# Shared-expert output accumulated straight into the residual rows on the Vector engine, with its output bias added earlier on GpSimd

A Trainium2 kernel in raw Bass, reviewed for correctness before it was run.

## The reference

~~~python
import numpy as np
import jax
import jax.numpy as jnp
def _softmax(x, axis=-1):
    return jax.nn.softmax(x, axis=axis)
def _gelu(x):
    return jax.nn.gelu(x, approximate=True)
def _silu(x):
    return jax.nn.silu(x)
def _sigmoid(x):
    return jax.nn.sigmoid(x)
def _layernorm(x, axis=-1, eps=1e-05):
    m = jnp.mean(x, axis=axis, keepdims=True)
    v = jnp.var(x, axis=axis, keepdims=True)
    return (x - m) / jnp.sqrt(v + eps)
def _scatter_add(tgt, idx, src, axis=0):
    return tgt.at[idx].add(src)
def _segment_sum(src, seg, n):
    return jax.ops.segment_sum(src, seg, n)
kernel_name = 'mk_decoder_preln_d1_seqx_r4_5ba5f8'
def setup_inputs(seed: int=0):
    np.random.seed(seed)
    _w = jnp.asarray
    def _rec_inputs():
        import jax
        import jax.numpy as jnp
        _rk = jax.random.key(seed)
        x = -0.0003929 + 0.9999 * jax.random.normal(jax.random.fold_in(_rk, 1), (4, 1024, 256), jnp.float32)
        _lenS = 1024 - jax.random.randint(jax.random.fold_in(_rk, 7), (4,), 0, max(1, 1024 // 4) + 1, jnp.int32)
        _lenS2 = 77 - jax.random.randint(jax.random.fold_in(_rk, 8), (4,), 0, max(1, 77 // 4) + 1, jnp.int32)
        _ctx_1024P = jax.random.normal(jax.random.fold_in(_rk, 11), (4, 16, 256), jnp.float32)
        _ctx_1024c = jax.random.dirichlet(jax.random.fold_in(_rk, 511), 0.3 * jnp.ones((16,), jnp.float32), (4, 77))
        _ctx_1024t = jnp.einsum('bsk,bkd->bsd', _ctx_1024c, _ctx_1024P)
        _ctx_1024t = _ctx_1024t * jax.lax.rsqrt(jnp.mean(jnp.square(_ctx_1024t)) + 1e-12) * 0.953939
        ctx_1024 = 2.81802e-05 + 1.00001 * (_ctx_1024t + 0.3 * jax.random.normal(jax.random.fold_in(_rk, 611), (4, 77, 256), jnp.float32))
        return (x, ctx_1024)
    x, ctx_1024 = _rec_inputs()
    def _L0_attn_setup():
        import jax, jax.numpy as jnp
        import numpy as np
        B, S, H, HS, BLK = (4, 1024, 16, 256, 64)
        D = HS // H
        key = jax.random.key(seed)
        ks = jax.random.split(key, 7)
        s = np.float32(1.0 / np.sqrt(HS))
        return {'hidden_states': jax.random.normal(ks[0], (B, S, HS), jnp.float32), 'Wq': jax.random.normal(ks[1], (HS, HS), jnp.float32) * s, 'bq': jax.random.normal(ks[2], (HS,), jnp.float32) * s, 'Wk': jax.random.normal(ks[3], (HS, HS), jnp.float32) * s, 'bk': jax.random.normal(ks[4], (HS,), jnp.float32) * s, 'Wv': jax.random.normal(ks[5], (HS, HS), jnp.float32) * s, 'bv': jax.random.normal(ks[6], (HS,), jnp.float32) * s}
    _L0_attn_all = _L0_attn_setup()
    _L0_attn_in = {k: v for k, v in _L0_attn_all.items() if k in ('Wq', 'bq', 'Wk', 'bk', 'Wv', 'bv')}
    del _L0_attn_all
    def _L0_xattn_setup():
        import jax, jax.numpy as jnp
        import numpy as np
        B, L, D = (8, 512, 256)
        key = jax.random.key(seed)
        ks = jax.random.split(key, 9)
        scale = 1.0 / np.sqrt(D)
        return {'query_source': jax.random.normal(ks[0], (B, L, D), dtype=jnp.float32), 'key_source': jax.random.normal(ks[1], (B, L, D), dtype=jnp.float32), 'value_source': jax.random.normal(ks[2], (B, L, D), dtype=jnp.float32), 'Wq': jax.random.normal(ks[3], (D, D), dtype=jnp.float32) * scale, 'bq': jnp.zeros((D,), dtype=jnp.float32), 'Wk': jax.random.normal(ks[4], (D, D), dtype=jnp.float32) * scale, 'bk': jnp.zeros((D,), dtype=jnp.float32), 'Wv': jax.random.normal(ks[5], (D, D), dtype=jnp.float32) * scale, 'bv': jnp.zeros((D,), dtype=jnp.float32)}
    _L0_xattn_all = _L0_xattn_setup()
    _L0_xattn_in = {k: v for k, v in _L0_xattn_all.items() if k in ('Wq', 'bq', 'Wk', 'bk', 'Wv', 'bv')}
    del _L0_xattn_all
    def _L0_ffn_setup():
        import jax, jax.numpy as jnp
        import numpy as np
        from jax import lax
        D_MODEL = 256
        INTER = 256
        N_EXPERTS = 8
        TOP_K = 2
        ROUTE_SCALE = 1.0
        B, S = (2, 1024)
        key = jax.random.key(seed)
        ks = jax.random.split(key, 16)
        sc_d = 1.0 / np.sqrt(D_MODEL)
        sc_f = 1.0 / np.sqrt(INTER)
        inp = {'x': jax.random.normal(ks[0], (B, S, D_MODEL), dtype=jnp.float32), 'gate_w': jax.random.normal(ks[1], (N_EXPERTS, D_MODEL), dtype=jnp.float32) * sc_d, 'w1': jax.random.normal(ks[2], (N_EXPERTS, D_MODEL, INTER), dtype=jnp.float32) * sc_d, 'b1': jnp.zeros((N_EXPERTS, INTER), dtype=jnp.float32), 'w2': jax.random.normal(ks[3], (N_EXPERTS, INTER, D_MODEL), dtype=jnp.float32) * sc_f, 'b2': jnp.zeros((N_EXPERTS, D_MODEL), dtype=jnp.float32), 'w3': jax.random.normal(ks[4], (N_EXPERTS, D_MODEL, INTER), dtype=jnp.float32) * sc_d, 'b3': jnp.zeros((N_EXPERTS, INTER), dtype=jnp.float32), 'sw1': jax.random.normal(ks[5], (D_MODEL, INTER), dtype=jnp.float32) * sc_d, 'sb1': jnp.zeros((INTER,), dtype=jnp.float32), 'sw2': jax.random.normal(ks[6], (INTER, D_MODEL), dtype=jnp.float32) * sc_f, 'sb2': jnp.zeros((D_MODEL,), dtype=jnp.float32), 'sw3': jax.random.normal(ks[7], (D_MODEL, INTER), dtype=jnp.float32) * sc_d, 'sb3': jnp.zeros((INTER,), dtype=jnp.float32)}
        return inp
    _L0_ffn_all = _L0_ffn_setup()
    _L0_ffn_in = {k: v for k, v in _L0_ffn_all.items() if k in ('gate_w', 'w1', 'b1', 'w2', 'b2', 'w3', 'b3', 'sw1', 'sb1', 'sw2', 'sb2', 'sw3', 'sb3')}
    del _L0_ffn_all
    return {'x': x, 'ctx_1024': ctx_1024, 'L0_attn_Wq': _L0_attn_in['Wq'], 'L0_attn_bq': _L0_attn_in['bq'], 'L0_attn_Wk': _L0_attn_in['Wk'], 'L0_attn_bk': _L0_attn_in['bk'], 'L0_attn_Wv': _L0_attn_in['Wv'], 'L0_attn_bv': _L0_attn_in['bv'], 'L0_xattn_Wq': _L0_xattn_in['Wq'], 'L0_xattn_bq': _L0_xattn_in['bq'], 'L0_xattn_Wk': _L0_xattn_in['Wk'], 'L0_xattn_bk': _L0_xattn_in['bk'], 'L0_xattn_Wv': _L0_xattn_in['Wv'], 'L0_xattn_bv': _L0_xattn_in['bv'], 'L0_ffn_gate_w': _L0_ffn_in['gate_w'], 'L0_ffn_w1': _L0_ffn_in['w1'], 'L0_ffn_b1': _L0_ffn_in['b1'], 'L0_ffn_w2': _L0_ffn_in['w2'], 'L0_ffn_b2': _L0_ffn_in['b2'], 'L0_ffn_w3': _L0_ffn_in['w3'], 'L0_ffn_b3': _L0_ffn_in['b3'], 'L0_ffn_sw1': _L0_ffn_in['sw1'], 'L0_ffn_sb1': _L0_ffn_in['sb1'], 'L0_ffn_sw2': _L0_ffn_in['sw2'], 'L0_ffn_sb2': _L0_ffn_in['sb2'], 'L0_ffn_sw3': _L0_ffn_in['sw3'], 'L0_ffn_sb3': _L0_ffn_in['sb3']}
def reference(x, ctx_1024, L0_attn_Wq, L0_attn_bq, L0_attn_Wk, L0_attn_bk, L0_attn_Wv, L0_attn_bv, L0_xattn_Wq, L0_xattn_bq, L0_xattn_Wk, L0_xattn_bk, L0_xattn_Wv, L0_xattn_bv, L0_ffn_gate_w, L0_ffn_w1, L0_ffn_b1, L0_ffn_w2, L0_ffn_b2, L0_ffn_w3, L0_ffn_b3, L0_ffn_sw1, L0_ffn_sb1, L0_ffn_sw2, L0_ffn_sb2, L0_ffn_sw3, L0_ffn_sb3):
    import jax
    import jax.numpy as jnp
    def _L0_attn_ref(hidden_states, Wq, bq, Wk, bk, Wv, bv):
        import jax, jax.numpy as jnp
        import numpy as np
        B, S, H, HS, BLK = (4, 1024, 16, 256, 64)
        D = HS // H
        b, m, _ = hidden_states.shape
        h, d, wm = (H, D, BLK)
        wn = wm
        nb = m // wm
        scale = np.float32(1.0 / np.sqrt(d))
        def heads(x):
            return x.reshape(b, m, h, d).transpose(0, 2, 1, 3)
        q = heads(hidden_states @ Wq.T + bq)
        k = heads(hidden_states @ Wk.T + bk)
        v = heads(hidden_states @ Wv.T + bv)
        qb = q.reshape(b, h, nb, wm, d)
        kb = k.reshape(b, h, nb, wn, d)
        vb = v.reshape(b, h, nb, wn, d)
        def attend(qx, kx, vx):
            scores = jnp.einsum('bhqd,bhkd->bhqk', qx, kx) * scale
            return jnp.einsum('bhqk,bhkd->bhqd', jax.nn.softmax(scores, axis=-1), vx)
        first_ctx = attend(qb[:, :, 0], k, v)[:, :, None]
        k2 = jnp.concatenate([kb[:, :, 0], kb[:, :, 1], kb[:, :, 2], kb[:, :, -1]], axis=2)
        v2 = jnp.concatenate([vb[:, :, 0], vb[:, :, 1], vb[:, :, 2], vb[:, :, -1]], axis=2)
        second_ctx = attend(qb[:, :, 1], k2, v2)[:, :, None]
        exp_k = jnp.concatenate([kb[:, :, 1:-3], kb[:, :, 2:-2], kb[:, :, 3:-1]], axis=3)
        exp_v = jnp.concatenate([vb[:, :, 1:-3], vb[:, :, 2:-2], vb[:, :, 3:-1]], axis=3)
        mq = qb[:, :, 2:-2]
        inner = jnp.einsum('bhlqd,bhlkd->bhlqk', mq, exp_k) * scale
        first_band = jnp.einsum('bhlqd,bhkd->bhlqk', mq, kb[:, :, 0]) * scale
        last_band = jnp.einsum('bhlqd,bhkd->bhlqk', mq, kb[:, :, -1]) * scale
        band = jnp.concatenate([first_band, inner, last_band], axis=-1)
        aw = jax.nn.softmax(band, axis=-1)
        mid_ctx = jnp.einsum('bhlqk,bhlkd->bhlqd', aw[..., wn:4 * wn], exp_v)
        mid_ctx = mid_ctx + jnp.einsum('bhlqk,bhkd->bhlqd', aw[..., :wn], vb[:, :, 0])
        mid_ctx = mid_ctx + jnp.einsum('bhlqk,bhkd->bhlqd', aw[..., -wn:], vb[:, :, -1])
        k3 = jnp.concatenate([kb[:, :, 0], kb[:, :, -3], kb[:, :, -2], kb[:, :, -1]], axis=2)
        v3 = jnp.concatenate([vb[:, :, 0], vb[:, :, -3], vb[:, :, -2], vb[:, :, -1]], axis=2)
        second_last_ctx = attend(qb[:, :, -2], k3, v3)[:, :, None]
        last_ctx = attend(qb[:, :, -1], k, v)[:, :, None]
        ctx = jnp.concatenate([first_ctx, second_ctx, mid_ctx, second_last_ctx, last_ctx], axis=2)
        return ctx.reshape(b, h, m, d).transpose(0, 2, 1, 3).reshape(b, m, h * d)
    def _L0_xattn_ref(query_source, key_source, value_source, Wq, bq, Wk, bk, Wv, bv):
        import jax, jax.numpy as jnp
        import numpy as np
        B, L, D = (8, 512, 256)
        q = query_source @ Wq + bq
        k = key_source @ Wk + bk
        v = value_source @ Wv + bv
        scores = jnp.einsum('bqd,bkd->bqk', q, k)
        attn = jax.nn.softmax(scores, axis=-1)
        out = jnp.einsum('bqk,bkd->bqd', attn, v)
        return out
    def _L0_ffn_ref(x, gate_w, w1, b1, w2, b2, w3, b3, sw1, sb1, sw2, sb2, sw3, sb3):
        import jax, jax.numpy as jnp
        import numpy as np
        from jax import lax
        D_MODEL = 256
        INTER = 256
        N_EXPERTS = 8
        TOP_K = 2
        ROUTE_SCALE = 1.0
        B, S = (2, 1024)
        Bx, Sx, D = x.shape
        xt = x.reshape(-1, D)
        scores = jax.nn.softmax((xt @ gate_w.T).astype(jnp.float32), axis=-1)
        top_vals, top_idx = lax.top_k(scores, TOP_K)
        weights = (top_vals * ROUTE_SCALE).astype(x.dtype)
        combine = jnp.sum(jax.nn.one_hot(top_idx, N_EXPERTS, dtype=x.dtype) * weights[..., None], axis=1)
        def body(acc, p):
            W1, B1, W2, B2, W3, B3, c = p
            h = jax.nn.silu(xt @ W1 + B1) * (xt @ W3 + B3)
            return (acc + c[:, None] * (h @ W2 + B2), None)
        y, _ = lax.scan(body, jnp.zeros_like(xt), (w1, b1, w2, b2, w3, b3, combine.T))
        z = jax.nn.silu(xt @ sw1 + sb1) * (xt @ sw3 + sb3) @ sw2 + sb2
        return (y + z).reshape(Bx, Sx, D)
    x = x + _L0_attn_ref(_layernorm(x, axis=-1), L0_attn_Wq, L0_attn_bq, L0_attn_Wk, L0_attn_bk, L0_attn_Wv, L0_attn_bv)
    x = x + _L0_xattn_ref(_layernorm(x, axis=-1), ctx_1024, ctx_1024, L0_xattn_Wq, L0_xattn_bq, L0_xattn_Wk, L0_xattn_bk, L0_xattn_Wv, L0_xattn_bv)
    x = x + _L0_ffn_ref(_layernorm(x, axis=-1), L0_ffn_gate_w, L0_ffn_w1, L0_ffn_b1, L0_ffn_w2, L0_ffn_b2, L0_ffn_w3, L0_ffn_b3, L0_ffn_sw1, L0_ffn_sb1, L0_ffn_sw2, L0_ffn_sb2, L0_ffn_sw3, L0_ffn_sb3)
    return x
_drawn_inputs = setup_inputs
def setup_inputs(seed=0):
    import zlib
    import numpy as np
    out = dict(_drawn_inputs(seed))
    spreads = {'L0_xattn_bq': (0.0, 0.1),
     'L0_xattn_bk': (0.0, 0.8),
     'L0_xattn_bv': (0.0, 0.1),
     'L0_ffn_b1': (0.0, 0.479),
     'L0_ffn_b2': (0.0, 0.3),
     'L0_ffn_b3': (0.0, 0.489),
     'L0_ffn_sb1': (0.0, 0.1),
     'L0_ffn_sb2': (0.0, 0.1),
     'L0_ffn_sb3': (0.0, 0.1)}
    factors = {'L0_attn_bq': 3.439, 'L0_attn_bk': 8.0}
    for name, (base, spread) in spreads.items():
        noise = np.random.default_rng([zlib.crc32(name.encode()), seed]).standard_normal(out[name].shape)
        drawn = base * np.exp(spread * noise) if base else spread * noise
        out[name] = jnp.asarray(drawn.astype(out[name].dtype))
    for name, factor in factors.items():
        out[name] = (out[name] * factor).astype(out[name].dtype)
    return out
~~~

## The kernel before

This version passed the check below.

Parts that the change does not touch are left out, as marked.

~~~python
import numpy as np
import concourse.bass as bass
from concourse import mybir
from contextlib import ExitStack
BATCH, TOKENS, DIM = 4, 1024, 256
HEADS, HEAD_DIM, BLOCK = 16, 16, 64
KEYS = 77
P = 128
TILES = TOKENS // P
HALF = 4
CHUNKS = DIM // P
HH = HEADS // 2
VW = HEAD_DIM + 1
VPAD = HH * VW + 32 - VW
STEPS = TILES + 1
UNIT_STEPS = 2 * STEPS
EPS = 1e-5
SCALE = HEAD_DIM ** -0.5
SHIFT = 64.0
MAX_SLOTS = HH * STEPS
R0_MAX, R1_MAX = MAX_SLOTS // 2, MAX_SLOTS // 2
R0_FIRST, R0_ROUND = R0_MAX + 1, R0_MAX + 5
R0_BEFORE = R0_FIRST - 2
R1_ROUND = R1_MAX
MAX_PER_STEP = 5
SHIFT_ROW = P - 2
OUT_AT = STEPS + 2
PRIOR_OUT_AT = 2
SHIFT_AT = UNIT_STEPS - 3
ALL_TILES = BATCH * TILES
EXPERTS, TOP_K = 8, 2
GROUP = 2 * P
SHARED_BLOCKS = BATCH * TOKENS // GROUP
BLOCKS = -(-(BATCH * TOKENS * TOP_K // GROUP + EXPERTS - 1) // 4) * 4
LIST_BLOCKS = BATCH * TOKENS // GROUP
ID_COL, GATE_COL = DIM, DIM + 1
ROW = GATE_COL + EXPERTS
NO_TOKEN = 1 << 20
W_SCALE = 16.0
BUFS = 8
def work0_uses(ahead, what, j=0):
    def maxima(step):
        return -(-MAX_PER_STEP * (step + 1) // 2) if ahead else 0
    return {"prior_out1": maxima(PRIOR_OUT_AT + j) + j + 1, "out0": maxima(OUT_AT + j) + j + 3, "shift": R0_MAX + 5, "out1": j + 5}[what]
def need(engine, sem, value):
    if not isinstance(value, int) or value > 0:
        engine.wait_ge(sem, value)
def program(nc, x, wq, wk, wv, bq, bk, bv, ctxT, xwqT, xwk, xwv, xbq, xbk, xbv, gateT, w_all, b1, b3, b2, out):
    f32, f16, i32, u32 = mybir.dt.float32, mybir.dt.float16, mybir.dt.int32, mybir.dt.uint32
    ALU, ACT, AX = mybir.AluOpType, mybir.ActivationFunctionType, mybir.AxisListType
    qk_dram = nc.dram_tensor("qk_parts", [BATCH, 2, 4, P, TOKENS], f16, kind="Internal").ap()
    v_dram = nc.dram_tensor("v_rows", [BATCH, 2, TILES, P, HH * VW], f32, kind="Internal").ap()
    slots = nc.dram_tensor("slots", [BLOCKS * GROUP, ROW], f32, kind="Internal").ap()
    with ExitStack() as ctx:
        def sb(name, shape, dt=f32, scope=ctx):
            return scope.enter_context(nc.sbuf_tensor(name, shape, dt))
        def sem(name):
            return ctx.enter_context(nc.semaphore(name))
        def sems(name, n):
            return [sem(f"{name}{i}") for i in range(n)]
        X = sb("x_rows", [P, BATCH * TILES, DIM])
# ... lines 62 to 64 left out
        ps = ctx.enter_context(nc.psum_tensor("banks", [P, 8, 512], f32))
        ST = [ps[:, 0:2, :], ps[:, 2:4, :]]
        PO = ps[:, 4:6, :]
        WORK = [ps[:, 6, :], ps[:, 7, :]]
        with ExitStack() as early:
            def sb(name, shape, dt=f32):
                return early.enter_context(nc.sbuf_tensor(name, shape, dt))
# ... lines 72 to 82 left out
            V = [sb(f"v{i}", [P, 3, TILES, VPAD]) for i in range(2)]
# ... lines 84 to 93 left out
        def sb(name, shape, dt=f32):
            return ctx.enter_context(nc.sbuf_tensor(name, shape, dt))
# ... lines 96 to 106 left out
        G = sb("G", [P, CHUNKS, BATCH * KEYS])
# ... lines 108 to 144 left out
        sil, h_f = ([xn3[i][:, 2 * j:2 * j + 2, :] for j in range(2)] for i in range(2))
        y_sb = [xn2[:, 2 * j:2 * j + 2, :] for j in range(2)]
        eps_added = sem("eps_added")
        fills_ready, filled_in = sem("fills_ready"), sem("filled_in")
# ... lines 149 to 159 left out
        dve_step, att_free = sem("dve_step"), sems("att_free", 2)
        out_done = sem("out_done")
        late_consts, xw_in = sem("late_consts"), sem("xw_in")
        kc_made, kc_kept, gv_made, gv_kept = sem("kc_made"), sem("kc_kept"), sem("gv_made"), sem("gv_kept")
        stat2, var2, rstd2, xn2_ready, turned2, xT2_copied = (sem(n) for n in ("stat2", "var2", "rstd2", "xn2_ready", "turned2", "xT2_copied"))
        stat3, var3, rstd3, xn3_ready, turned3, xT3_copied = (sem(n) for n in ("stat3", "var3", "rstd3", "xn3_ready", "turned3", "xT3_copied"))
        late_eps, rows_kept = sem("late_eps"), sems("rows_kept", 2)
        cs_made, neg_ready, cp_ready, cp_turned, cpT_copied, cv_made, rec_ready, x2_ready = (
            sem(n) for n in ("cs_made", "neg_ready", "cp_ready", "cp_turned", "cpT_copied", "cv_made", "rec_ready", "x2_ready"))
        pads = sem("pads")
        lg_made, lg_kept = sem("lg_made"), sem("lg_kept")
        raw_in, scaled, low_made = sems("raw_in", 2), sem("scaled"), sem("low_made")
        ff_bias_in, blank_ready, slots_blank = sem("ff_bias_in"), sem("blank_ready"), sem("slots_blank")
        route, exp_done, ranked, ids_ready, gates_ready = (sem(n) for n in ("route", "exp_done", "ranked", "ids_ready", "gates_ready"))
        dispatched = sem("dispatched")
        rows_in, scattered = sems("blk_rows_in", BUFS), sems("scattered", BUFS)
        x_turned, x_hi_made, x_lo_made = sem("x_turned"), sem("x_hi_made"), sem("x_lo_made")
        a_made, b_made, sil_made, h_made, h_hi_made, h_lo_made = (sem(n) for n in ("a_made", "b_made", "sil_made", "h_made", "h_hi_made", "h_lo_made"))
        y_made, y_read, y_ready, x_added = sem("y_made"), sem("y_read"), sem("y_ready"), sem("x_added")
        base_out = sem("base_out")
        block = ctx.enter_context(nc.Block())
        def x_parts(ap, b, sb_rows):
            base = b * TOKENS
            yield sb_rows[0:64, 0, :], ap[bass.ds(base, 64), :]
            yield sb_rows[64:128, 0, :], ap[bass.ds(base + TOKENS - 64, 64), :]
            yield sb_rows[:, 1:TILES, :], ap[bass.ds(base + 64, TOKENS - P), :].rearrange("(t p) d -> p t d", p=P)
        def halves(eng, before, after):
            before(0, 0)
            with eng.Fori(0, BATCH - 1) as b:
                before(b, 1)
                after(b, 0)
                before(b + 1, 0)
                after(b, 1)
            before(BATCH - 1, 1)
            after(BATCH - 1, 0)
            after(BATCH - 1, 1)
        def rounds(eng, first, unit):
# ... lines 197 to 202 left out
        def each_half(eng, step):
            step(0, 0)
            with eng.Fori(0, BATCH - 1) as b:
                step(b, 1, inner=True)
                step(b + 1, 0, inner=True)
            step(BATCH - 1, 1)
        def halves_at(b, s):
# ... lines 210 to 213 left out
        class Block:
# ... lines 215 to 217 left out
            def __add__(self, d):
                up, k = divmod(self.k + d, BUFS)
                return Block(self.quad + up, k)
        def each_block(eng, step, count):
            for i in range(3):
                step(Block(0, i), range(count))
# ... lines 224 to 226 left out
            for i in range(3 + count - BUFS, count + 2):
                step(Block(i // BUFS, i % BUFS), range(count))
        def exists(block, known):
            return known is None or block.n in known
        @block.gpsimd
        def _(pool):
            nc.gpsimd.memset(ident[:], 0.0).then_inc(consts, 1)
            pool.wait_ge(consts, 1)
            nc.gpsimd.affine_select(out=ident[:], in_=ident[:], compare_op=ALU.not_equal, fill=1.0, base=0,
                                    pattern=[[-1, P]], channel_multiplier=1).then_inc(consts, 1)
            pool.wait_ge(consts, 2)
            nc.gpsimd.tensor_copy(ident16[:], ident[:]).then_inc(consts, 1)
            nc.gpsimd.memset(halves_neg[:], -0.5).then_inc(consts, 1)
            filled = 4
            def fill(ap, value):
                nonlocal filled
                pool.wait_ge(consts, filled)
                nc.gpsimd.memset(ap, value).then_inc(consts, 1)
                filled += 1
            for i in range(2):
# ... lines 247 to 254 left out
            def rsqrt(b, s):
                n = 2 * b + s
                wait_apart(pool, var_ready, n + 1)
                nc.gpsimd.tensor_scalar(var_eps[:], meanvar[s][:, :, 1], EPS, None, ALU.add).then_inc(eps_added, 1)
                pool.wait_ge(eps_added, n + 1)
                nc.gpsimd.tensor_tensor(rstd[s][:], var_eps[:], halves_neg[:], ALU.pow).then_inc(rstd_ready, 1)
            with pool.Fori(0, BATCH) as b:
                rsqrt(b, 0)
                rsqrt(b, 1)
            def shift_rows(b, hf, first=None):
                R = 2 * b + hf - 1
# ... lines 266 to 269 left out
            def add_group(b, hf, g, at):
                for j in range(2):
                    pool.wait_ge(work_used[0], at[j])
                    rows = X[:, bass.ds(b * TILES + HALF * j, HALF), (hf * HH + 4 * g) * HEAD_DIM:(hf * HH + 4 * g + 4) * HEAD_DIM]
                    nc.gpsimd.tensor_tensor(rows, rows, att[j][:].rearrange("p t h d -> p t (h d)"), ALU.add).then_inc(att_free[j], 1)
            def unit(b, hf, ahead, prior):
                before = R0_BEFORE + R0_ROUND * (2 * b + hf)
# ... lines 277 to 287 left out
            def made(instruction):
# ... lines 289 to 291 left out
                pool.wait_ge(late_consts, done)
            made(nc.gpsimd.memset(ones[:], 1.0))
            made(nc.gpsimd.memset(every[:], 1.0))
            made(nc.gpsimd.affine_select(out=before[:], in_=every[:], compare_op=ALU.is_gt, fill=0.0, base=0,
                                         pattern=[[1, P]], channel_multiplier=-1))
            made(nc.gpsimd.iota(e_i[:], pattern=[[1, EXPERTS]], base=-EXPERTS, channel_multiplier=0))
            made(nc.gpsimd.tensor_copy(e_f[:], e_i[:]))
            made(nc.gpsimd.iota(s_i[:], pattern=[[GROUP, LIST_BLOCKS]], base=0, channel_multiplier=0))
            made(nc.gpsimd.tensor_copy(s_f[:], s_i[:]))
            made(nc.gpsimd.iota(blk_i[:], pattern=[[1, BLOCKS]], base=0, channel_multiplier=0))
            made(nc.gpsimd.tensor_copy(blk_f[:], blk_i[:]))
            made(nc.gpsimd.iota(token_id[:].rearrange("p (b t) -> p b t", b=BATCH), pattern=[[TOKENS, BATCH], [P, TILES]],
                                base=-BLOCK, channel_multiplier=1))
            first_tiles = token_id[:].rearrange("p (b t) -> p b t", b=BATCH)[:, :, 0]
            made(nc.gpsimd.iota(first_tiles[0:BLOCK], pattern=[[TOKENS, BATCH]], base=0, channel_multiplier=1))
            made(nc.gpsimd.iota(first_tiles[BLOCK:P], pattern=[[TOKENS, BATCH]], base=TOKENS - BLOCK, channel_multiplier=1))
            made(nc.gpsimd.tensor_copy(rows[:, :, ID_COL:ID_COL + 1].bitcast(i32), token_id[:].unsqueeze(2)))
            made(nc.gpsimd.memset(blank[:], 0.0))
            made(nc.gpsimd.memset(blank[:, ID_COL:ID_COL + 1].bitcast(i32), NO_TOKEN))
            def norm_scale(n, turn, var, mv, var_eps, rs, ready):
                wait_apart(pool, var, n + 1)
                nc.gpsimd.tensor_scalar(var_eps[:], mv[:, :, 1], EPS, None, ALU.add).then_inc(late_eps, 1)
                pool.wait_ge(late_eps, turn + 1)
                nc.gpsimd.tensor_tensor(rs[:], var_eps[:], halves_neg[:], ALU.pow).then_inc(ready, 1)
            def low_part(n, s):
                pool.wait_ge(scaled, n + 1)
                nc.gpsimd.tensor_tensor(w_lo[:, n, :, :, :].rearrange("p a c d -> p (a c d)"), w_raw[s][:].rearrange("p a c d -> p (a c d)"),
                                        w_hi[:, n, :, :, :].rearrange("p a c d -> p (a c d)"), ALU.subtract).then_inc(low_made, 1)
            norm_scale(0, 0, var2, mv2, var_eps, rs2, rstd2)
            def step(b, s, inner=False):
                n = halves_at(b, s)
                last = not inner and s == 1
                if not last:
                    norm_scale(n + 1, 2 * n + 1, var2, mv2, var_eps, rs2, rstd2)
                if inner or last:
                    low_part(n - 1, 1 - s)
                norm_scale(n, 2 * n + 2 if not last else 2 * n + 1, var3, mv3, var_eps3, rs3, rstd3)
            each_half(pool, step)
            low_part(EXPERTS - 1, 1)
            low_part(EXPERTS, 0)
            pool.wait_ge(ids_ready, 1)
            pool.wait_ge(gates_ready, 1)
            for s in range(2):
                pool.wait_ge(rows_kept[s], 16 * BATCH)
            pool.wait_ge(slots_blank, 16 * (BLOCKS // 4))
            for t in range(ALL_TILES):
                for k in range(TOP_K):
                    pool.indirect_dma_start(out=slots, out_offset=bass.IndirectOffsetOnAxis(ap=slot[:, k, t:t + 1], axis=0),
                                            in_=rows[:, t, :], in_offset=None, bounds_check=BLOCKS * GROUP - 1,
                                            oob_is_err=True).then_inc(dispatched, 16)
            def shared_step(i, known):
                if exists(i + -2, known):
                    y = i + -2
                    pool.wait_ge(y_read, y.n + 1)
                    tiles = X[:, bass.ds(2 * y.n, 2), :]
                    nc.gpsimd.tensor_tensor(tiles, tiles, y_sb[y.k % 2][:], ALU.add).then_inc(x_added, 1)
            each_block(pool, shared_step, SHARED_BLOCKS)
            pool.wait_ge(base_out, 48 * BATCH)
            def expert_step(i, known):
                if exists(i + -2, known):
                    y = i + -2
                    wait_apart(pool, y_ready, y.n + 1)
                    prior = y + -1
                    if not isinstance(y.n, int) or y.n > 0:
                        wait_apart(pool, scattered[prior.k], 32 * (prior.quad + 1))
                    for t in range(2):
                        pool.indirect_dma_start(out=out, out_offset=bass.IndirectOffsetOnAxis(
                            ap=blk_rows[y.k][:, t, ID_COL:ID_COL + 1].bitcast(u32), axis=0),
                            in_=y_sb[y.k % 2][:, t, :], in_offset=None, bounds_check=BATCH * TOKENS - 1, oob_is_err=False,
                            compute_op=ALU.add).then_inc(scattered[y.k], 16)
            each_block(pool, expert_step, BLOCKS)
            for k in range(BUFS):
                pool.wait_ge(scattered[k], 32 * (BLOCKS // BUFS))
        @block.sync
        def _(sp):
# ... lines 367 to 400 left out
            for i in range(2):
                for st in (Kst[i], Qst[i]):
                    sp.dma_start(st[32:SHIFT_ROW, :, :], fills[32:SHIFT_ROW, 0:1, :].broadcast_to([SHIFT_ROW - 32, HH, TOKENS])).then_inc(filled_in, 16)
                sp.dma_start(Kst[i][SHIFT_ROW:P, :, :], fills[SHIFT_ROW:P, 1:2, :].broadcast_to([2, HH, TOKENS])).then_inc(filled_in, 16)
            with sp.Fori(0, 2) as b:
                store(b, 0)
# ... lines 407 to 430 left out
            for bias, dram in ((b1_sb, b1), (b3_sb, b3)):
                sp.dma_start(bias[:].rearrange("p e c -> p (e c)"), dram).then_inc(ff_bias_in, 16)
            sp.dma_start(b2_all[:], b2.partition_broadcast(P)).then_inc(ff_bias_in, 16)
            def load_weights(e, s):
                sp.dma_start(w_raw[s][:].rearrange("p a c d -> p (a c) d"), w_all[e, :, :].rearrange("(a p) d -> p a d", p=P)).then_inc(raw_in[s], 16)
# ... lines 436 to 439 left out
            for i in range(BLOCKS // 4):
                rows_of = slots[8 * P * i:8 * P * i + 8 * P, :].rearrange("(t p) c -> p t c", p=P)
                sp.dma_start(rows_of, blank[:].unsqueeze(1).broadcast_to([P, 8, ROW])).then_inc(slots_blank, 16)
            def keep_rows(n, s):
                sp.wait_ge(xn3_ready, n + 1)
                sp.dma_start(rows[:, bass.ds(HALF * n, HALF), 0:DIM], xn3[s][:]).then_inc(rows_kept[s], 16)
            with sp.Fori(0, EXPERTS // 2 - 1) as half:
                for s in range(2):
# ... lines 448 to 454 left out
            def load_shared(at):
                sp.dma_start(blk_rows[at.k][:], rows[:, bass.ds(2 * at.n, 2), :]).then_inc(rows_in[at.k], 16)
            for s in range(2):
                sp.wait_ge(rows_kept[s], 16 * BATCH)
            sp.wait_ge(gates_ready, 1)
            for k in range(BUFS):
                if k == BUFS // 2:
                    sp.wait_ge(low_made, EXPERTS + 1)
                load_shared(Block(0, k))
            with sp.Fori(1, SHARED_BLOCKS // BUFS) as quad:
                for k in range(BUFS):
                    sp.wait_ge(x_turned, BUFS * quad + k - BUFS + 1)
                    load_shared(Block(quad, k))
            def load_expert(at):
                sp.dma_start(blk_rows[at.k][:], slots[bass.ds(GROUP * at.n, GROUP), :].rearrange("(t p) c -> p t c", p=P)).then_inc(rows_in[at.k], 16)
            sp.wait_ge(dispatched, 16 * TOP_K * ALL_TILES)
            for k in range(BUFS):
                sp.wait_ge(x_turned, SHARED_BLOCKS - BUFS + k + 1)
                load_expert(Block(0, k))
            sp.wait_ge(x_added, SHARED_BLOCKS)
            for b in range(BATCH):
                for src, dst in x_parts(out, b, X[:, b * TILES:(b + 1) * TILES, :]):
                    sp.dma_start(dst, src).then_inc(base_out, 16)
            with sp.Fori(1, BLOCKS // BUFS) as quad:
                for k in range(BUFS):
                    sp.wait_ge(scattered[k], 32 * quad)
                    load_expert(Block(quad, k))
            sp.wait_ge(base_out, 48 * BATCH)
        @block.vector
        def _(dve):
            def moments(b, s):
                n = 2 * b + s
                dve.wait_ge(x_in, 48 * (b + 1))
                for t in range(HALF):
                    last = nc.vector.bn_stats(stats[:, t, :], X[:, b * TILES + s * HALF + t, :])
                last.then_inc(ln_step, 1)
                wait_apart(dve, ln_step, n + 1)
                for t in range(HALF):
                    last = nc.vector.bn_aggr(meanvar[s][:, t, :], stats[:, t, :])
                last.then_inc(var_ready, 1)
            def norm(b, s):
                n = 2 * b + s
                dve.wait_ge(rstd_ready, n + 1)
                dve.wait_ge(var_ready, n + 1)
                need(dve, turned[s], b)
                for t in range(HALF):
                    last = nc.vector.tensor_scalar(xn[s][:, t, :], X[:, b * TILES + s * HALF + t, :], meanvar[s][:, t, 0:1],
                                                   rstd[s][:, t:t + 1], ALU.subtract, ALU.mult)
                last.then_inc(xn_ready, 1)
            nc.vector.memset(fills[:, 0, :], 0.0).then_inc(fills_ready, 1)
# ... lines 505 to 507 left out
            def split(b, s, ahead=None):
                n = 2 * b + s
                for i in range(4):
# ... lines 511 to 517 left out
                    nc.vector.scalar_tensor_tensor(out=qk_lo[s][:, i, :], in0=ps[:, i, :], scalar=qk_bias[:, i:i + 1],
                                                   in1=qk_hi[s][:, i, :], op0=ALU.add, op1=ALU.subtract).then_inc(qk_split, 1)
                for j in range(2):
                    dve.wait_ge(v_made[s], 2 * b + j + 1)
# ... lines 522 to 550 left out
            def shift(uses, b, hf):
# ... lines 552 to 556 left out
                hi, lo = (mm[:, 64 * k:64 * k + 64].rearrange("p (h t) -> p h t", t=TILES) for k in range(2))
                nc.vector.tensor_scalar(hi, mx[:, :, 0:TILES], -1.0 / SHIFT, None, ALU.mult).then_inc(dve_step, 1)
                dve.wait_ge(dve_step, 3 * n + 2)
                nc.vector.scalar_tensor_tensor(out=lo, in0=mx[:, :, 0:TILES], scalar=-1.0 / SHIFT, in1=hi,
                                               op0=ALU.mult, op1=ALU.subtract).then_inc(dve_step, 1)
                dve.wait_ge(work_full[0], uses.next(0))
                dve.wait_ge(m_in[hf], 32 * b)
                nc.vector.tensor_copy(mT[hf][:], WORK[0].bitcast(f16)[:, 0:P]).then_inc(work_used[0], 1)
            def normalise(uses, b, hf, g, halves):
                G = 4 * b + 2 * hf + g
                for j in halves:
# ... lines 568 to 572 left out
                    nc.vector.tensor_tensor(att[j][:], o[:, :, :, 0:HEAD_DIM],
                                            rcp[:].unsqueeze(3).broadcast_to([P, HALF, 4, HEAD_DIM]), ALU.mult).then_inc(work_used[0], 1)
            def first():
                uses = Uses([0, 0])
# ... lines 577 to 579 left out
            def unit(b, hf, ahead, prior):
                R = 2 * b + hf
# ... lines 582 to 626 left out
            norm(0, mv2, rs2, rstd2, xn2, [], xn2_ready)
            def step(b, s, inner=False):
                n = halves_at(b, s)
                last = not inner and s == 1
# ... lines 631 to 655 left out
            def keep_logits(n):
                dve.wait_ge(lg_made, n + 1)
                nc.vector.tensor_copy(logits[:, bass.ds(HALF * n, HALF), :], ps[:, 0, 320:320 + HALF * EXPERTS].rearrange("p (t e) -> p t e", e=EXPERTS)).then_inc(lg_kept, 1)
            each_half(dve, step)
            norm3(2 * BATCH - 1, BATCH - 1, 1)
# ... lines 661 to 691 left out
            nc.vector.scalar_tensor_tensor(out=rows[:, :, GATE_COL:GATE_COL + EXPERTS], in0=t8b[:], scalar=W_SCALE ** -2,
                                           in1=gate_probs[:], op0=ALU.mult, op1=ALU.mult).then_inc(gates_ready, 1)
            dve.wait_ge(ranked, 1)
            link(nc.vector.tensor_copy(cnt[0][:], ps[:, 2, 0:ALL_TILES * EXPERTS].rearrange("p (t e) -> p t e", e=EXPERTS)))
# ... lines 696 to 717 left out
            for k in range(TOP_K):
                link(nc.vector.tensor_tensor(t8b[:], t8a[:], oh[k][:], ALU.mult))
                link(nc.vector.tensor_reduce(slot_f[:, k, :], t8b[:], AX.X, ALU.add))
            nc.vector.tensor_copy(slot[:], slot_f[:]).then_inc(ids_ready, 1)
            link(nc.vector.tensor_tensor(blk_cmp[:], blk_f[:].unsqueeze(2).broadcast_to([1, BLOCKS, EXPERTS - 1]),
                                         ends[0:1, 0:EXPERTS - 1].unsqueeze(1).broadcast_to([1, BLOCKS, EXPERTS - 1]), ALU.is_ge))
            link(nc.vector.tensor_reduce(blk_f[:], blk_cmp[:], AX.X, ALU.add))
            nc.vector.tensor_copy(blk_e[:], blk_f[:]).then_inc(ids_ready, 1)
            dve.wait_ge(ff_bias_in, 48)
            nc.vector.tensor_scalar(b3_sb[:], b3_sb[:], W_SCALE, None, ALU.mult)
            link(nc.vector.tensor_scalar(b2_all[:, 0:EXPERTS, :], b2_all[:, 0:EXPERTS, :], W_SCALE ** 2, None, ALU.mult))
            def ff_step(shared, first):
                def step(i, known):
                    a = i + -1
                    if exists(a, known):
                        n = first + a.n
                        e = EXPERTS if shared else dve.value_load(blk_e[0:1, bass.ds(a.n, 1)], min_val=0, max_val=EXPERTS - 1)
                        dve.wait_ge(sil_made, n + 1)
                        dve.wait_ge(b_made, n + 1)
                        need(dve, h_hi_made, n - 1)
                        for m in range(CHUNKS):
                            last = nc.vector.scalar_tensor_tensor(out=h_f[a.k % 2][:, m, :], in0=ps[:, 4 + a.k % 2, GROUP * m:GROUP * m + GROUP],
                                                                  scalar=b3_sb[:, e, m:m + 1], in1=sil[a.k % 2][:, m, :], op0=ALU.add, op1=ALU.mult)
                        last.then_inc(h_made, 1)
                    t = i + 1
                    if exists(t, known):
                        split_x(t, first)
                    if exists(a, known):
                        n = first + a.n
                        dve.wait_ge(h_hi_made, n + 1)
                        nc.vector.tensor_tensor(h_lo[a.k % 2][:], h_f[a.k % 2][:], h_hi[a.k % 2][:], ALU.subtract).then_inc(h_lo_made, 1)
                    y = i + -2
                    if shared:
                        if exists(y, known):
                            n = first + y.n
                            dve.wait_ge(y_made, n + 1)
                            need(dve, x_added, n - 1)
                            nc.vector.scalar_tensor_tensor(out=y_sb[y.k % 2][:], in0=ps[:, 6 + y.k % 2, :].rearrange("p (t d) -> p t d", t=2), scalar=W_SCALE ** -2,
                                                           in1=b2_all[:, EXPERTS:EXPERTS + 1, :].broadcast_to([P, 2, DIM]),
                                                           op0=ALU.mult, op1=ALU.add).then_inc(y_read, 1)
                    else:
                        if exists(y, known):
                            e = dve.value_load(blk_e[0:1, bass.ds(y.n, 1)], min_val=0, max_val=EXPERTS - 1)
                            dve.wait_ge(y_read, first + y.n + 1)
                            for t_ in range(2):
                                last = nc.vector.scalar_tensor_tensor(out=y_sb[y.k % 2][:, t_, :], in0=b2_all[:, e, :],
                                                                      scalar=blk_rows[y.k][:, t_, bass.ds(GATE_COL + e, 1)],
                                                                      in1=y_sb[y.k % 2][:, t_, :], op0=ALU.mult, op1=ALU.add)
                            last.then_inc(y_ready, 1)
                return step
            def split_x(t, first):
                n = first + t.n
                dve.wait_ge(x_hi_made, n + 1)
                nc.vector.tensor_tensor(x_lo[t.k % 2][:].rearrange("p c t -> p (c t)"), ps[:, t.k % 2, :],
                                        x_hi[t.k % 2][:].rearrange("p c t -> p (c t)"), ALU.subtract).then_inc(x_lo_made, 1)
            split_x(Block(0, 0), 0)
            each_block(dve, ff_step(True, 0), SHARED_BLOCKS)
            split_x(Block(0, 0), SHARED_BLOCKS)
            each_block(dve, ff_step(False, SHARED_BLOCKS), BLOCKS)
        @block.scalar
        def _(act):
# ... lines 779 to 794 left out
            def copy_out(b, hf, g):
                G = 4 * b + 2 * hf + g
                act.wait_ge(pv_done[2], UNIT_STEPS // 3 * (2 * b + hf) + (STEPS // 3) * (g + 1))
                nc.scalar.copy(oT[:], PO).then_inc(ot_full, 1)
            def unit(b, hf, ahead, prior):
                R = 2 * b + hf
# ... lines 801 to 832 left out
            def split_weights(n, s, times):
                act.wait_ge(raw_in[s], 16 * times)
                flat = w_raw[s][:].rearrange("p a c d -> p (a c d)")
                nc.scalar.mul(w_hi[:, n, :, :, :].rearrange("p a c d -> p (a c d)"), flat, W_SCALE)
                nc.scalar.mul(flat, flat, W_SCALE).then_inc(scaled, 1)
            copy_xT(0, 0, turned2, 1, xT2[0], [], xT2_copied)
            def step(b, s, inner=False):
                n = halves_at(b, s)
                first, last = not inner and s == 0, not inner and s == 1
# ... lines 842 to 857 left out
            nc.scalar.activation(gate_probs[:], logits[:], ACT.Exp).then_inc(exp_done, 1)
            act.wait_ge(ff_bias_in, 48)
            def high_x(t, first):
                n = first + t.n
                act.wait_ge(x_turned, n + 1)
                need(act, b_made, n - 1)
                nc.scalar.copy(x_hi[t.k % 2][:].rearrange("p c t -> p (c t)"), ps[:, t.k % 2, :]).then_inc(x_hi_made, 1)
            def ff_step(shared, first):
                def step(i, known):
                    a = i + -1
                    if exists(a, known):
                        n = first + a.n
                        e = EXPERTS if shared else act.value_load(blk_e[0:1, bass.ds(a.n, 1)], min_val=0, max_val=EXPERTS - 1)
                        act.wait_ge(a_made, n + 1)
                        need(act, h_made, n - 1)
                        for m in range(CHUNKS):
                            last = nc.scalar.activation(sil[a.k % 2][:, m, :], ps[:, 2 + a.k % 2, GROUP * m:GROUP * m + GROUP], ACT.Silu,
                                                        bias=b1_sb[:, e, m:m + 1], scale=1.0 / W_SCALE)
                        last.then_inc(sil_made, 1)
                    t = i + 1
                    if exists(t, known):
                        high_x(t, first)
                    if exists(a, known):
                        n = first + a.n
                        act.wait_ge(h_made, n + 1)
                        need(act, y_made, n - 1)
                        nc.scalar.copy(h_hi[a.k % 2][:], h_f[a.k % 2][:]).then_inc(h_hi_made, 1)
                    y = i + -2
                    if not shared and exists(y, known):
                        e = act.value_load(blk_e[0:1, bass.ds(y.n, 1)], min_val=0, max_val=EXPERTS - 1)
                        act.wait_ge(y_made, first + y.n + 1)
                        prior = y + -2
                        need(act, scattered[prior.k], 32 * (prior.quad + 1))
                        for t_ in range(2):
                            last = nc.scalar.activation(y_sb[y.k % 2][:, t_, :], ps[:, 6 + y.k % 2, DIM * t_:DIM * t_ + DIM], ACT.Copy,
                                                        scale=blk_rows[y.k][:, t_, bass.ds(GATE_COL + e, 1)])
                        last.then_inc(y_read, 1)
                return step
            high_x(Block(0, 0), 0)
            each_block(act, ff_step(True, 0), SHARED_BLOCKS)
            act.wait_ge(ids_ready, 2)
            act.wait_ge(x_added, SHARED_BLOCKS)
            high_x(Block(0, 0), SHARED_BLOCKS)
            each_block(act, ff_step(False, SHARED_BLOCKS), BLOCKS)
        @block.tensor
        def _(pe):
            pe.wait_ge(consts, 3)
            pe.wait_ge(w_in, 96)
            def turn(b, s):
                n = 2 * b + s
                pe.wait_ge(xn_ready, n + 1)
                pe.wait_ge(xT_copied, n)
                for c in range(CHUNKS):
                    for t in range(HALF):
                        last = nc.tensor.transpose(ps[:, 6 + c, P * t:P * t + P], xn[s][:, t, P * c:P * c + P], ident[:])
                last.then_inc(turned[s], 1)
            def project(b, s):
                n = 2 * b + s
                pe.wait_ge(xT_copied, n + 1)
                pe.wait_ge(qk_split, 4 * n)
# ... lines 918 to 940 left out
            def max_slot(uses, i, hf):
                h, j = divmod(i, STEPS)
                r = i % 2
                K, Q, W = Kst[hf][0:SHIFT_ROW, h, :], Qst[hf][0:SHIFT_ROW, h, :], WORK[r]
# ... lines 945 to 961 left out
            def scores(b, hf, q, p):
                R = 2 * b + hf
                g, step = divmod(q, STEPS)
                if True:
                    pe.wait_ge(exped[p], UNIT_STEPS * R + q)
                    for k in range(2):
                        h = 4 * g + 2 * p + k
                        K, Q, S = Kst[hf][:, h, :], Qst[hf][:, h, :], ST[p][:, k, :]
# ... lines 970 to 985 left out
            def values(b, hf, q):
                R = 2 * b + hf
# ... lines 988 to 995 left out
                key_tile = max(step - 1, 0)
                def add(which, cols, tokens, start=False, stop=False):
                    for k in range(4):
                        bank, at = divmod(tokens.start, 512)
# ... lines 1000 to 1019 left out
            def turn_out(uses, b, hf, g, halves):
                G = 4 * b + 2 * hf + g
# ... lines 1022 to 1034 left out
            def unit(b, hf, ahead, prior):
                R = 2 * b + hf
# ... lines 1037 to 1104 left out
            def step(b, s, inner=False):
# ... lines 1106 to 1108 left out
                if not first:
                    pe.wait_ge(lg_kept, n - 1) if not isinstance(n, int) else need(pe, lg_kept, n - 1)
                nc.tensor.matmul(ps[:, 0, 0:HALF * KEYS].rearrange("p (t k) -> p t k", k=KEYS), ones[:],
                                 g0[:, bass.ds(KEYS * b, KEYS)].unsqueeze(1).broadcast_to([1, HALF, KEYS]), start=True, stop=True)
                for t in range(HALF):
                    S = ps[:, 0, KEYS * t:KEYS * t + KEYS]
# ... lines 1115 to 1143 left out
            PARTS = ((w_hi, 0), (w_lo, 0), (w_hi, 1))
# ... lines 1145 to 1152 left out
            def ff_step(shared, first):
                def expert(of):
                    return EXPERTS if shared else pe.value_load(blk_e[0:1, bass.ds(of.n, 1)], min_val=0, max_val=EXPERTS - 1)
                def step(i, known):
                    if exists(i + 1, known):
                        turn_x(i + 1, first)
# ... lines 1159 to 1172 left out
                    if exists(a, known):
# ... lines 1174 to 1178 left out
                        for t in range(2):
                            for c in range(CHUNKS):
                                for j, (w, lo) in enumerate(PARTS):
                                    last = nc.tensor.matmul(ps[:, 6 + r, DIM * t:DIM * t + DIM], (h_lo if lo else h_hi)[r][:, c, P * t:P * t + P],
                                                            w[:, e, 2, c, :], start=(c == 0 and j == 0), stop=(c == 1 and j == 2))
                        last.then_inc(y_made, 1)
                return step
            turn_x(Block(0, 0), 0)
# ... lines 1187 to 1189 left out
def kernel(**inputs):
# ... lines 1191 to 1207 left out
    args = [nc.dram_tensor("in_" + k, a.shape, _mybir.dt.from_np(a.dtype), kind="ExternalInput").ap() for k, a in arrays.items()]
    out = nc.dram_tensor("y", (BATCH * TOKENS, DIM), _mybir.dt.float32, kind="ExternalOutput").ap()
# ... lines 1210 to 1213 left out
~~~

## The change

The shared expert's second-layer result is no longer staged in `y_sb` and added to `X` by GpSimd. The Vector engine reads it from PSUM, scales it by `W_SCALE ** -2` and accumulates in place into the residual rows. Its bias row is added to `X` in advance by GpSimd, half by half, once layer norm 3 has consumed each half. This drops a GpSimd pass and the `x_added` handshakes, and base output now starts when `y_read` reaches the number of shared blocks.

~~~diff
--- before.py
+++ after.py
@@ -174,9 +174,9 @@
         dispatched = sem("dispatched")
         rows_in, scattered = sems("blk_rows_in", BUFS), sems("scattered", BUFS)
         x_turned, x_hi_made, x_lo_made = sem("x_turned"), sem("x_hi_made"), sem("x_lo_made")
         a_made, b_made, sil_made, h_made, h_hi_made, h_lo_made = (sem(n) for n in ("a_made", "b_made", "sil_made", "h_made", "h_hi_made", "h_lo_made"))
-        y_made, y_read, y_ready, x_added = sem("y_made"), sem("y_read"), sem("y_ready"), sem("x_added")
+        y_made, y_read, y_ready, shared_bias_in_x = sem("y_made"), sem("y_read"), sem("y_ready"), sem("shared_bias_in_x")
         base_out = sem("base_out")
         block = ctx.enter_context(nc.Block())
         def x_parts(ap, b, sb_rows):
             base = b * TOKENS
@@ -316,8 +316,13 @@
             def low_part(n, s):
                 pool.wait_ge(scaled, n + 1)
                 nc.gpsimd.tensor_tensor(w_lo[:, n, :, :, :].rearrange("p a c d -> p (a c d)"), w_raw[s][:].rearrange("p a c d -> p (a c d)"),
                                         w_hi[:, n, :, :, :].rearrange("p a c d -> p (a c d)"), ALU.subtract).then_inc(low_made, 1)
+            def add_shared_bias(n):
+                pool.wait_ge(xn3_ready, n + 1)
+                tiles = X[:, bass.ds(HALF * n, HALF), :]
+                nc.gpsimd.tensor_tensor(tiles, tiles, b2_all[:, EXPERTS:EXPERTS + 1, :].broadcast_to([P, HALF, DIM]), ALU.add).then_inc(shared_bias_in_x, 1)
+            pool.wait_ge(ff_bias_in, 48)
             norm_scale(0, 0, var2, mv2, var_eps, rs2, rstd2)
             def step(b, s, inner=False):
                 n = halves_at(b, s)
                 last = not inner and s == 1
@@ -325,9 +330,12 @@
                     norm_scale(n + 1, 2 * n + 1, var2, mv2, var_eps, rs2, rstd2)
                 if inner or last:
                     low_part(n - 1, 1 - s)
                 norm_scale(n, 2 * n + 2 if not last else 2 * n + 1, var3, mv3, var_eps3, rs3, rstd3)
+                if inner or last:
+                    add_shared_bias(n - 1)
             each_half(pool, step)
+            add_shared_bias(2 * BATCH - 1)
             low_part(EXPERTS - 1, 1)
             low_part(EXPERTS, 0)
             pool.wait_ge(ids_ready, 1)
             pool.wait_ge(gates_ready, 1)
@@ -338,15 +346,8 @@
                 for k in range(TOP_K):
                     pool.indirect_dma_start(out=slots, out_offset=bass.IndirectOffsetOnAxis(ap=slot[:, k, t:t + 1], axis=0),
                                             in_=rows[:, t, :], in_offset=None, bounds_check=BLOCKS * GROUP - 1,
                                             oob_is_err=True).then_inc(dispatched, 16)
-            def shared_step(i, known):
-                if exists(i + -2, known):
-                    y = i + -2
-                    pool.wait_ge(y_read, y.n + 1)
-                    tiles = X[:, bass.ds(2 * y.n, 2), :]
-                    nc.gpsimd.tensor_tensor(tiles, tiles, y_sb[y.k % 2][:], ALU.add).then_inc(x_added, 1)
-            each_block(pool, shared_step, SHARED_BLOCKS)
             pool.wait_ge(base_out, 48 * BATCH)
             def expert_step(i, known):
                 if exists(i + -2, known):
                     y = i + -2
@@ -470,9 +471,9 @@
             sp.wait_ge(dispatched, 16 * TOP_K * ALL_TILES)
             for k in range(BUFS):
                 sp.wait_ge(x_turned, SHARED_BLOCKS - BUFS + k + 1)
                 load_expert(Block(0, k))
-            sp.wait_ge(x_added, SHARED_BLOCKS)
+            sp.wait_ge(y_read, SHARED_BLOCKS)
             for b in range(BATCH):
                 for src, dst in x_parts(out, b, X[:, b * TILES:(b + 1) * TILES, :]):
                     sp.dma_start(dst, src).then_inc(base_out, 16)
             with sp.Fori(1, BLOCKS // BUFS) as quad:
@@ -750,12 +751,13 @@
                     if shared:
                         if exists(y, known):
                             n = first + y.n
                             dve.wait_ge(y_made, n + 1)
-                            need(dve, x_added, n - 1)
-                            nc.vector.scalar_tensor_tensor(out=y_sb[y.k % 2][:], in0=ps[:, 6 + y.k % 2, :].rearrange("p (t d) -> p t d", t=2), scalar=W_SCALE ** -2,
-                                                           in1=b2_all[:, EXPERTS:EXPERTS + 1, :].broadcast_to([P, 2, DIM]),
-                                                           op0=ALU.mult, op1=ALU.add).then_inc(y_read, 1)
+                            if isinstance(y.n, int) and y.n == 0:
+                                dve.wait_ge(shared_bias_in_x, 2 * BATCH)
+                            tiles = X[:, bass.ds(2 * y.n, 2), :]
+                            nc.vector.scalar_tensor_tensor(out=tiles, in0=ps[:, 6 + y.k % 2, :].rearrange("p (t d) -> p t d", t=2), scalar=W_SCALE ** -2,
+                                                           in1=tiles, op0=ALU.mult, op1=ALU.add).then_inc(y_read, 1)
                     else:
                         if exists(y, known):
                             e = dve.value_load(blk_e[0:1, bass.ds(y.n, 1)], min_val=0, max_val=EXPERTS - 1)
                             dve.wait_ge(y_read, first + y.n + 1)
@@ -895,9 +897,8 @@
                 return step
             high_x(Block(0, 0), 0)
             each_block(act, ff_step(True, 0), SHARED_BLOCKS)
             act.wait_ge(ids_ready, 2)
-            act.wait_ge(x_added, SHARED_BLOCKS)
             high_x(Block(0, 0), SHARED_BLOCKS)
             each_block(act, ff_step(False, SHARED_BLOCKS), BLOCKS)
         @block.tensor
         def _(pe):
~~~

## The check

The check is the build for the chip, then a run in the instruction-level simulator with its race detector on. The run must end, and the outputs must be finite and agree with the reference within bounds. The ways it can end:

A. it passes
B. a data race: two accesses to the same memory (SBUF, PSUM or DRAM) that nothing orders, a PSUM bank conflict among them
C. a semaphore race: a wait that different increments can meet, or an increment or clear that is not ordered with a wait and can change what the wait sees
D. deadlock or hang: instructions wait on each other for ever, whether the build finds the cycle, the simulator stops, or the run times out
E. NaN or inf turns up in an output or on the way
F. wrong values: finite, but they differ from the reference by more than the check allows
G. a read of memory that was never written or still holds another tile's data, or an access out of bounds
H. the build refuses the kernel: no space, an operand or instruction that the hardware rules do not allow, or a check of the builder such as low-precision accumulation
I. the chip stops the program with an error

## The review, before the run

**X: old readers against the early bias add.** GpSimd now writes half n of `X` after `pool.wait_ge(xn3_ready, n + 1)`. `keep_rows` uses the same count for the finished `xn3`, so the third norm has read its rows by then. Layer norm 3's statistics come earlier still, so the bias cannot leak into the normalised rows.

**Count of bias adds.** `each_half` runs `step(0,0)`, three trips of two inner steps, then `step(3,1)`. The `inner or last` guard calls `add_shared_bias` for 0 to 6, and the call after the loop does 7. That is 8 increments against `dve.wait_ge(shared_bias_in_x, 2 * BATCH)` = 8. The wait sits at `y.n == 0`. That block comes in the statically unrolled prefix (i = 2), where `y.n` is a Python int, so the wait is emitted before any in-place add.

**Bias row.** `pool.wait_ge(ff_bias_in, 48)` matches three DMAs of 16. The Vector engine later scales only `b2_all[:, 0:EXPERTS, :]`, while GpSimd reads row `EXPERTS`. The bytes are disjoint and the shared row stays unscaled, as the old code used it.

**Deadlock in GpSimd's step.** At step n GpSimd waits for norm 3 of half n-1. That norm needs `rstd3` of n-1, issued one step before. The Vector engine can need at most `rstd2` of n+1, low part n-1 and `rstd3` of n in its own step n, and GpSimd issues all of these before the new wait. The last norm, `norm3(2 * BATCH - 1, ...)`, follows the loop on the Vector engine, and its `rstd3` is issued in GpSimd's last step. Weight reloads hang on `low_made`, which runs ahead of the bias add in each step. The new `ff_bias_in` wait would cycle only if the unseen sync lines before the bias loads waited on cross-attention norms. Those loads precede the weight stream and appear to need only the end of attention.

**y_read, the least trusted place.** The Vector engine makes increments 1 to 16 and ScalarE makes the rest. `sp.wait_ge(y_read, SHARED_BLOCKS)` is sound only if ScalarE cannot supply the sixteenth. The removed `act.wait_ge(x_added, SHARED_BLOCKS)` used to guarantee that.

Without it, ScalarE's first expert increment is in step i = 2. By then it has passed `act.wait_ge(h_made, n + 1)` for expert blocks 0 and 1, so `h_made` is at least 18. The Vector engine makes `h_made` 17 and 18 in its expert phase, after its last shared step (i = 17, y = 15) in program order. Its sixteenth `y_read` therefore precedes ScalarE's first. The same chain covers TensorE's PSUM bank reuse at n = 17, provided its unseen wait is on `y_read` of the block two back.

**Other protection lost with x_added.**
- `y_sb` has no shared-phase user any more, so ScalarE's first expert write has nothing to collide with. Its earlier life as `xn2` ended with `turned2`.
- `x_hi` at n = 16 is guarded by `b_made` >= 15.
- `sil` is guarded by `h_made` >= 15.
- `h_hi` is guarded by `y_made` >= 15. All three are the steady two-buffer rules.

**Base output.** Sync reads `X` after 16 `y_read` increments, which cover all 32 tiles at two per block. GpSimd still waits for `base_out` at 192 before scatter-adding.

**Operands.** The in-place `scalar_tensor_tensor` takes one PSUM input and one SBUF input, both [128, 2, 256], within the PSUM page's limit of one PSUM tensor input per VectorE instruction. Dynamic slices of `X` with `bass.ds(2 * y.n, 2)` were already used on GpSimd. The broadcast of the bias row to [128, 4, 256] is an ordinary zero-step read.

**Numerics.** Only the order of two fp32 additions changes.

**Leftover names.** Every visible use of `x_added` is gone.

Chances: A 88%, B 3%, C 3%, D 3%, E 0.3%, F 1%, G 0.5%, H 1%, I 0.2%.

Forecast: A

## The result

The version passed the check.

## Why

The check passed. No earlier try and no run with a part left out is shown, so the reasons below come from reading the code.

**Old readers of `X` against the bias.** GpSimd adds the bias only after `pool.wait_ge(xn3_ready, n + 1)`. The third norm of that half has then been made, and `keep_rows` copies `xn3`, not `X`. Without that wait the bias could reach rows that layer norm 3 still reads: a race, or a wrong normalised input (not run).

**Number of bias adds.** `each_half` gives one first step, six inner steps and one last step. The guard `if inner or last` calls `add_shared_bias` with halves 0 to 6, and the call after the loop handles half 7. That makes 8 increments against `dve.wait_ge(shared_bias_in_x, 2 * BATCH)`, which is 8. Without the last call the count stops at 7. The Vector engine would then stay at that wait for ever (not run).

**GpSimd and the Vector engine on the same tiles.** The wait is emitted when `y.n` is the Python integer 0. `each_block` starts with `for i in range(3)` and passes `Block(0, i)`, so at i = 2 the block two back is number 0. The wait therefore precedes every in-place add on that engine. It covers all eight halves, so later trips need none. Without it, no wait in the lines shown would directly order the in-place adds on the last two halves after GpSimd's bias adds there; that order would rest on an indirect chain through `low_made`, which GpSimd raises for the shared weights after its last bias add and whose wait on TensorE is not shown (not run).

**The bias row.** GpSimd reads row `EXPERTS` of `b2_all` after `ff_bias_in` reaches 48, the full sum of three DMAs. The Vector engine scales only `b2_all[:, 0:EXPERTS, :]`. A slice including the last row could put the scaled bias into `X`, or race with its reader (not run).

**Base output.** The sync engine waits for `y_read` at 16. The Vector engine makes increments 1 to 16, one per shared block of two tiles, which covers 32 tiles. Those adds follow the bias wait, so this one wait also orders the GpSimd writes before the DMA.

ScalarE increments `y_read` too, and its own `x_added` wait is gone. In the expert phase its first increment comes at i = 2. Before it, at the same step, stands `act.wait_ge(h_made, n + 1)` for block 1, so `h_made` has reached 18. The Vector engine makes increments 17 and 18 of `h_made` only after its last shared step in program order. No ScalarE increment can therefore stand in for the sixteenth. The wait for `h_made` at 17 in step i = 1 already carries this order; a ScalarE increment ahead of every such wait could have let a count of 16 be met early (not run).

**`y_sb`.** With the staging gone, the shared phase no longer writes or reads it. The removed `x_added` waits on the Vector engine and ScalarE had protected that buffer; the sync engine's had protected `X`. Under the name `y_sb` only the expert phase now uses it; its bytes are those of `xn2` from the second norm.

**Numerics.** The scale and the addition stay in fp32. Only the order of the two additions changes.

**Not settled.** The Vector engine's steps around the third norm and TensorE's waits on `y_read` are left out above. That no cycle forms there, and that the PSUM banks are reused safely, rests on the pass. The change in run time is not shown.

## On a chip

The pass leaves open whether the chip run is equally clean: by the Trainium skill's page on PSUM, the hardware does not arbitrate between engines on one bank and quadrant, so TensorE's reuse of banks 6 and 7 rests on waits partly left out above. The page on SBUF says GpSimd and VectorE share a port pair under an exclusive lock, which can change the timing of GpSimd's bias pass. Nothing shown measures either.

## The review in hindsight

The forecast was right. The step that decided it was the work on `y_read`, called "the least trusted place". The change put base output behind a wait at 16 on a semaphore that two engines increment, and removed `act.wait_ge(x_added, SHARED_BLOCKS)`. The review found the ordering that remains: ScalarE's first expert increment stands behind `h_made` of at least 18, which the Vector engine produces only after its last shared block. That closes the doubt with counts rather than with trust in the author.

The count of eight bias adds and the static place of the `shared_bias_in_x` wait were also worked out, not assumed.

The deadlock paragraph is weaker. Its statement that the Vector engine "can need at most `rstd2` of n+1, low part n-1 and `rstd3` of n" concerns lines left out above, so it was an inference that the pass agrees with. The proviso on TensorE's bank reuse was marked as such.

## What to carry to other kernels

When a handshake is removed, list everything it ordered, not only the buffer it was named for; here it also kept one engine's increments of a shared semaphore away from another engine's wait. When two engines increment one semaphore, show for each wait which increments can have arrived, by following the remaining waits in program order. When an add is moved earlier into a buffer that others still read, find the last reader and the semaphore that proves it done, and count the increments over first, inner and last steps.
